# Reordering of the layer-1 matmul group (x terms before aggregate terms) on TensorE, with the PE schedule around it, and earlier window-start reads on SP

A Trainium2 kernel in raw Bass, reviewed for correctness before it was run.

## The reference

~~~python
import numpy as np
import jax
import jax.numpy as jnp
def _softmax(x, axis=-1):
    return jax.nn.softmax(x, axis=axis)
def _gelu(x):
    return jax.nn.gelu(x, approximate=True)
def _silu(x):
    return jax.nn.silu(x)
def _sigmoid(x):
    return jax.nn.sigmoid(x)
def _layernorm(x, axis=-1, eps=1e-05):
    m = jnp.mean(x, axis=axis, keepdims=True)
    v = jnp.var(x, axis=axis, keepdims=True)
    return (x - m) / jnp.sqrt(v + eps)
def _scatter_add(tgt, idx, src, axis=0):
    return tgt.at[idx].add(src)
def _segment_sum(src, seg, n):
    return jax.ops.segment_sum(src, seg, n)
kernel_name = 'mk_gnn_resnorm_d1_gnn_r64_1c26e5'
def setup_inputs(seed: int=0):
    np.random.seed(seed)
    _w = jnp.asarray
    def _rec_inputs():
        import jax
        import jax.numpy as jnp
        _gk = jax.random.key(seed)
        x = -0.0005121 + 1.001 * jax.random.normal(jax.random.fold_in(_gk, 1), (50000, 64), jnp.float32)
        src = jax.random.randint(jax.random.fold_in(_gk, 2), (25000,), 0, 50000, jnp.int32)
        dst = jax.random.randint(jax.random.fold_in(_gk, 3), (25000,), 0, 50000, jnp.int32)
        _o = jnp.argsort(dst, stable=True)
        src = src[_o]
        dst = dst[_o]
        edge_attr_64 = -9.77346e-05 + 0.999888 * jax.random.normal(jax.random.fold_in(_gk, 12), (25000, 64), jnp.float32)
        return (x, src, dst, edge_attr_64)
    x, src, dst, edge_attr_64 = _rec_inputs()
    def _L0_gnn_setup():
        import jax, jax.numpy as jnp
        import numpy as np
        N_NODES = 50000
        key = jax.random.key(seed)
        ks = jax.random.split(key, 8)
        d = 64
        n_edges = 12500
        h = 256
        in_dim = 3 * d
        return {'node_feat': jax.random.normal(ks[0], (N_NODES, d), dtype=jnp.float32), 'edge_feat': jax.random.normal(ks[1], (n_edges, d), dtype=jnp.float32), 'senders': jax.random.randint(ks[2], (n_edges,), 0, N_NODES, dtype=jnp.int32), 'receivers': jax.random.randint(ks[3], (n_edges,), 0, N_NODES, dtype=jnp.int32), 'W1': jax.random.normal(ks[4], (in_dim, h), dtype=jnp.float32) * (1.0 / np.sqrt(in_dim)), 'b1': jnp.zeros((h,), dtype=jnp.float32), 'W2': jax.random.normal(ks[5], (h, d), dtype=jnp.float32) * (1.0 / np.sqrt(h)), 'b2': jnp.zeros((d,), dtype=jnp.float32)}
    _L0_gnn_all = _L0_gnn_setup()
    _L0_gnn_in = {k: v for k, v in _L0_gnn_all.items() if k in ('W1', 'b1', 'W2', 'b2')}
    del _L0_gnn_all
    return {'x': x, 'src': src, 'dst': dst, 'edge_attr_64': edge_attr_64, 'L0_gnn_W1': _L0_gnn_in['W1'], 'L0_gnn_b1': _L0_gnn_in['b1'], 'L0_gnn_W2': _L0_gnn_in['W2'], 'L0_gnn_b2': _L0_gnn_in['b2']}
def reference(x, src, dst, edge_attr_64, L0_gnn_W1, L0_gnn_b1, L0_gnn_W2, L0_gnn_b2):
    import jax
    import jax.numpy as jnp
    def _L0_gnn_ref(node_feat, edge_feat, senders, receivers, W1, b1, W2, b2):
        import jax, jax.numpy as jnp
        import numpy as np
        N_NODES = 50000
        in_agg = jax.ops.segment_sum(edge_feat, receivers, num_segments=N_NODES)
        out_agg = jax.ops.segment_sum(edge_feat, senders, num_segments=N_NODES)
        upd_in = jnp.concatenate([in_agg, out_agg, node_feat], axis=1)
        hcat = jax.nn.relu(upd_in @ W1 + b1)
        return hcat @ W2 + b2
    x = _layernorm(x + _L0_gnn_ref(x, edge_attr_64, src, dst, L0_gnn_W1, L0_gnn_b1, L0_gnn_W2, L0_gnn_b2), axis=-1)
    return x
_drawn_inputs = setup_inputs
def setup_inputs(seed=0):
    import zlib
    import numpy as np
    out = dict(_drawn_inputs(seed))
    spreads = {'L0_gnn_b1': (0.0, 0.1), 'L0_gnn_b2': (0.0, 0.1)}
    factors = {}
    for name, (base, spread) in spreads.items():
        noise = np.random.default_rng([zlib.crc32(name.encode()), seed]).standard_normal(out[name].shape)
        drawn = base * np.exp(spread * noise) if base else spread * noise
        out[name] = jnp.asarray(drawn.astype(out[name].dtype))
    for name, factor in factors.items():
        out[name] = (out[name] * factor).astype(out[name].dtype)
    return out
~~~

## The kernel before

This version passed the check below.

Parts that the change does not touch are left out, as marked.

~~~python
import concourse.bass as bass
from concourse import mybir
from contextlib import ExitStack
ALU = mybir.AluOpType
ACT = mybir.ActivationFunctionType
F32 = mybir.dt.float32
F16 = mybir.dt.float16
I32 = mybir.dt.int32
AX_X = mybir.AxisListType.X
P = 128
D = 64
H = 256
N_NODES = 50000
N_EDGES = 25000
MACRO = 4 * P
MACROS = 98
N_PAD = MACROS * MACRO
BINS = N_PAD // P
ET = -(-N_EDGES // P)
E_PAD = ET * P
ROW = D + 2
TRASH = N_PAD
EPS = 1e-5
STEP = 14
PAIRS = STEP // 2
STEPS = ET // STEP
HALVES = [(0, 6), (6, STEP)]
BC = BINS // 4
PART = 3 * STEP
CUTS = [0] + [STEP + c for c in range(0, ET - STEP, PART)] + [ET]
PARTS = list(zip(CUTS[:-1], CUTS[1:]))
LOAD_PARTS = len(PARTS)
BAND = 32
BANDS = P // BAND
BAND_DMAS = 4
ROOM = [(0, 2, 1), (2, 6, 2), (6, 9, 3), (9, STEPS, BANDS)]
INIT_PARTS = 7
INIT_TILES = BINS // INIT_PARTS
FULL = 1 << 17
def gnn_kernel(nc, x, x_cols, src, dst, dst_next, edge, w1, b1, w2, b2, out):
    in_rows = nc.dram_tensor("in_rows", [N_PAD + P, ROW], F32)
    out_rows = nc.dram_tensor("out_rows", [N_PAD + P, ROW], F32)
    tables = [out_rows, in_rows]
    with ExitStack() as ctx:
        def sb(name, shape, dt=F32):
            return ctx.enter_context(nc.sbuf_tensor(name, shape, dt))
        def psum(name, shape, dt=F32):
            return ctx.enter_context(nc.psum_tensor(name, shape, dt))
        def sem(name):
            return ctx.enter_context(nc.semaphore(name))
        ident = sb("ident", [P, P])
        earlier = sb("earlier", [P, P])
        iota_row = sb("iota_row", [P, P])
        w_agg = sb("w_agg", [P, H])
        w_x = sb("w_x", [P, H])
        w_2 = sb("w_2", [P, 2, D])
        b_1 = sb("b_1", [P, 2])
# ... lines 58 to 93 left out
        unfit = sb("unfit", [1, 1], I32)
        window_start = sb("window_start", [1, BINS], I32)
        edge_part = [sb(f"edge_part{n}", [P, PART * D]) for n in range(2)]
        init = sb("init", [P, INIT_TILES, ROW])
# ... lines 98 to 110 left out
        hot = [[sb(f"hot{j}{b}", [P, 4, P]) for b in range(2)] for j in range(2)]
        agg_T = [sb(f"agg_T{b}", [P, MACRO]) for b in range(2)]
        x_T = [sb(f"x_T{b}", [P, MACRO // 2]) for b in range(2)]
        hid = [sb(f"hid{b}", [P, 2, MACRO]) for b in range(2)]
        xb = [sb(f"xb{b}", [P, 4, D]) for b in range(2)]
# ... lines 116 to 122 left out
        mean = [sb(f"mean{b}", [P, 4]) for b in range(2)]
        var_d = [sb(f"var_d{b}", [P, 4]) for b in range(2)]
        std = [sb(f"std{b}", [P, 4]) for b in range(2)]
        shift = [sb(f"shift{b}", [P, 4]) for b in range(2)]
        rstd = [sb(f"rstd{b}", [P, 4]) for b in range(2)]
        y_t = [sb(f"y_t{b}", [P, 4, D]) for b in range(2)]
        ps_agg = [psum(f"ps_agg{b}", [P, MACRO]) for b in range(2)]
        ps_hid = [psum(f"ps_hid{b}", [P, 2, MACRO]) for b in range(2)]
        ps_yT = psum("ps_yT", [P, MACRO])
        ps_y = psum("ps_y", [P, 4, P])
        ps_rank = [ps_yT, ps_y[:].rearrange("p j n -> p (j n)")]
        weights_in = sem("weights_in")
        ends_in = sem("ends_in")
        edges_in = [sem(f"edges_in{n}") for n in range(LOAD_PARTS)]
        zeros_made = sem("zeros_made")
        band_zeroed = [sem(f"band_zeroed{band}") for band in range(BANDS)]
        packed_ready = sem("packed_ready")
        edges_packed = sem("edges_packed")
        in_stored = sem("in_stored")
        prep_chain = sem("prep_chain")
        triangles = sem("triangles")
        hot_made = sem("hot_made")
        ranked = sem("ranked")
        pair_counted = sem("pair_counted")
        rank_read = sem("rank_read")
        slot_chain = sem("slot_chain")
        slots_made = sem("slots_made")
        rows_hot = sem("rows_hot")
        rows_picked = sem("rows_picked")
        start_chain = sem("start_chain")
        starts_turned = sem("starts_turned")
        staged = sem("staged")
        slot_made = sem("slot_made")
        scatters_begun = sem("scatters_begun")
        scattered = [sem(f"scattered{i}") for i in range(STEP)]
        worst_ready = sem("worst_ready")
        worst_turned = sem("worst_turned")
        verdict_chain = sem("verdict_chain")
        unfit_ready = sem("unfit_ready")
        tables_ready = sem("tables_ready")
        in_rows_new = sem("in_rows_new")
        consts = sem("consts")
        init_made = sem("init_made")
        table_settled = [sem("out_settled"), sem("in_settled")]
        idx_wide_ready = [sem(f"idx_wide_ready{j}") for j in range(2)]
        idx_row_ready = [sem(f"idx_row_ready{j}") for j in range(2)]
        same_ready = [sem(f"same_ready{j}") for j in range(2)]
        dup_chain = [sem(f"dup_chain{j}") for j in range(2)]
        additions_begun = sem("additions_begun")
        sums_ready = [sem(f"sums_ready{j}") for j in range(2)]
        stage_ready = [sem(f"stage_ready{j}") for j in range(2)]
        x_in = [sem(f"x_in{b}") for b in range(2)]
        out_rows_in = [sem(f"out_rows_in{b}") for b in range(2)]
        in_rows_in = [sem(f"in_rows_in{b}") for b in range(2)]
        local_ready = sem("local_ready")
        out_hot_ready = sem("out_hot_ready")
        agg_ready = sem("agg_ready")
        agg_copied = sem("agg_copied")
        hid_crossed = sem("hid_crossed")
        hid_ready = sem("hid_ready")
        relu_done = sem("relu_done")
        yT_ready = sem("yT_ready")
        yT_copied = sem("yT_copied")
        y_ready = sem("y_ready")
        part_added = sem("part_added")
        xb_ready = sem("xb_ready")
        res_ready = sem("res_ready")
        stats_ready = sem("stats_ready")
        mv_chain = sem("mv_chain")
        mv_ready = sem("mv_ready")
        std_ready = sem("std_ready")
        rstd_ready = sem("rstd_ready")
        shift_ready = sem("shift_ready")
        y_done = sem("y_done")
        stored = [sem(f"stored{b}") for b in range(2)]
        INIT = (INIT_PARTS + 1) * 16
        HALF = MACROS // 2
        block = ctx.enter_context(nc.Block())
        @block.sync
        def _(sp):
            for k, e in enumerate((src, dst, dst_next)):
                sp.dma_start(ends_i[:, k, :], e.rearrange("(p t) -> p t", p=P)).then_inc(ends_in, 16)
            edge_parts = edge.rearrange("(p t) d -> p (t d)", p=P)
            def load_edges(n):
                lo, hi = PARTS[n]
                if n >= 2:
                    sp.wait_ge(edges_packed, n - 1)
                sp.dma_start(edge_part[n % 2][:, 0:(hi - lo) * D], edge_parts[:, lo * D:hi * D]).then_inc(edges_in[n], 16)
            load_edges(0)
            sp.wait_ge(band_zeroed[0], BAND_DMAS * 16)
            load_edges(1)
            sp.dma_start(w_agg[:], w1[0:P, :]).then_inc(weights_in, 16)
            for half in range(2):
                sp.dma_start(w_x[half * D:(half + 1) * D, :], w1[P:P + D, :]).then_inc(weights_in, 16)
            sp.dma_start(w_2[:], w2.rearrange("(c p) d -> p c d", p=P)).then_inc(weights_in, 16)
            with nc.allow_non_contiguous_dma(reason="256 values"):
                sp.dma_start(b_1[:], b1.rearrange("(c p) -> p c", p=P)).then_inc(weights_in, 16)
            sp.dma_start(b_2[:], b2.rearrange("(o d) -> o d", o=1).to_broadcast([P, D])).then_inc(weights_in, 16)
            sp.wait_ge(packed_ready, 2)
            in_parts = in_rows[0:E_PAD, :].rearrange("(p t) d -> p (t d)", p=P)
            for n, (lo, hi) in enumerate(PARTS):
                sp.wait_ge(edges_packed, n + 1)
                if n:
                    sp.wait_ge(scattered[0], (hi // STEP - 1) * 16)
                sp.dma_start(in_parts[:, lo * ROW:hi * ROW], packed_rows[:, lo * ROW:hi * ROW]).then_inc(in_stored, 16)
                if n + 2 < LOAD_PARTS:
                    load_edges(n + 2)
            sp.wait_ge(in_stored, LOAD_PARTS * 16)
            sp.wait_ge(unfit_ready, 1)
            with sp.If(sp.value_load(unfit[0:1, 0:1], min_val=0, max_val=1) > 0):
                sp.wait_ge(tables_ready, 1)
                sp.sem_inc(in_rows_new, 1)
            def load_in_rows(k, b):
                m = k * 2 + b
                starts = nc.values_load_multi_w_load_instructions(window_start[0:1, bass.ds(m * 4, 4)], engines=(mybir.EngineType.SP,), min_val=0, max_val=N_PAD - P)[1]
                for j in range(4):
                    sp.dma_start(rows_t[1][b][:, j, :], in_rows[bass.ds(starts[j], P), :]).then_inc(in_rows_in[b], 16)
            def load_out_rows(k, b):
                m = k * 2 + b
                sp.dma_start(rows_t[0][b][:].rearrange("p j d -> p (j d)"), out_rows[bass.ds(m * MACRO, MACRO), :].rearrange("(p j) d -> p (j d)", p=P)).then_inc(out_rows_in[b], 16)
            def load_rows(k, b):
                m = k * 2 + b
                sp.wait_ge(agg_ready, m - 1)
                sp.wait_ge(out_hot_ready, m - 1)
                load_out_rows(k, b)
                load_in_rows(k, b)
            load_in_rows(0, 0)
            load_in_rows(0, 1)
            sp.wait_ge(tables_ready, 1)
            load_out_rows(0, 0)
            load_out_rows(0, 1)
            load_rows(1, 0)
            load_rows(1, 1)
            with sp.Fori(2, HALF) as k:
                for b in range(2):
                    load_rows(k, b)
        @block.gpsimd
        def _(pool):
            nc.gpsimd.memset(ident[:], 0.0).then_inc(init_made, 1)
            nc.gpsimd.memset(earlier[:], 1.0).then_inc(init_made, 1)
            nc.gpsimd.memset(before[:], 1.0).then_inc(init_made, 1)
            nc.gpsimd.memset(not_before[:], 1.0).then_inc(init_made, 1)
            nc.gpsimd.memset(ones[:], 1.0).then_inc(triangles, 1)
            nc.gpsimd.iota(tile_first[:], [[P, BINS]], base=0, channel_multiplier=0, allow_small_or_imprecise_dtypes=True).then_inc(triangles, 1)
            nc.gpsimd.iota(tile_first_col[:], [[BC * P, 4]], base=0, channel_multiplier=P, allow_small_or_imprecise_dtypes=True).then_inc(triangles, 1)
            nc.gpsimd.memset(row_length[:], float(ET)).then_inc(triangles, 1)
            nc.gpsimd.memset(one_col[:], 1.0).then_inc(triangles, 1)
            nc.gpsimd.iota(bin_iota[:], [[1, BINS]], base=0, channel_multiplier=0, allow_small_or_imprecise_dtypes=True).then_inc(triangles, 1)
            pool.wait_ge(init_made, 4)
            nc.gpsimd.affine_select(out=before[:], in_=before[:], compare_op=ALU.is_gt, fill=0.0, base=0, pattern=[[1, P]], channel_multiplier=-1).then_inc(triangles, 1)
            nc.gpsimd.affine_select(out=not_before[:], in_=not_before[:], compare_op=ALU.is_ge, fill=0.0, base=0, pattern=[[-1, P]], channel_multiplier=1).then_inc(triangles, 1)
            nc.gpsimd.affine_select(out=ident[:], in_=ident[:], compare_op=ALU.not_equal, fill=1.0, base=0, pattern=[[-1, P]], channel_multiplier=1).then_inc(consts, 1)
            nc.gpsimd.affine_select(out=earlier[:], in_=earlier[:], compare_op=ALU.is_gt, fill=0.0, base=0, pattern=[[-1, P]], channel_multiplier=1).then_inc(consts, 1)
            nc.gpsimd.memset(eps[:], EPS).then_inc(consts, 1)
            nc.gpsimd.memset(stage[0][:], 0.0).then_inc(consts, 1)
            nc.gpsimd.memset(stage[1][:], 0.0).then_inc(consts, 1)
            nc.gpsimd.iota(iota_row[:], [[1, P]], base=0, channel_multiplier=0, allow_small_or_imprecise_dtypes=True).then_inc(consts, 1)
            for b in range(2):
                nc.gpsimd.iota(base[b][:], [[P, 4]], base=b * MACRO, channel_multiplier=0, allow_small_or_imprecise_dtypes=True).then_inc(consts, 1)
            nc.gpsimd.iota(trash_row[:], [[0, 1]], base=TRASH, channel_multiplier=1, allow_small_or_imprecise_dtypes=True).then_inc(consts, 1)
            def scatter(u, i):
                t = u * STEP + i
                pool.wait_ge(staged, t + 1)
                pool.wait_ge(slot_made, t + 1)
                pool.sem_inc(scatters_begun, 1)
                nc.gpsimd.indirect_dma_start(
                    out=out_rows[:, :], out_offset=bass.IndirectOffsetOnAxis(ap=slot[i][:], axis=0),
                    in_=staged_rows[i][:], in_offset=None, bounds_check=N_PAD - 1, oob_is_err=False).then_inc(scattered[i], 16)
            for first, end, bands in ROOM:
                for band in range(bands):
                    pool.wait_ge(band_zeroed[band], BAND_DMAS * 16)
                with pool.Fori(first, end) as u:
                    for i in range(STEP):
                        scatter(u, i)
            for i in range(STEP):
                pool.wait_ge(scattered[i], 16 * STEPS)
            pool.wait_ge(in_stored, LOAD_PARTS * 16)
            def add_all():
                nc.gpsimd.memset(init[:], 0.0).then_inc(init_made, 1)
                pool.wait_ge(init_made, 5)
                nc.gpsimd.iota(init[:, :, D:D + 1], [[0, INIT_TILES]], base=0, channel_multiplier=1, allow_small_or_imprecise_dtypes=True).then_inc(init_made, 1)
                nc.gpsimd.iota(window_start[:], [[P, BINS]], base=0, channel_multiplier=0).then_inc(init_made, 1)
                for q in range(INIT_PARTS):
                    lo = q * INIT_TILES * P
                    if q:
                        for j in range(2):
                            pool.wait_ge(table_settled[j], 16 * q)
                    nc.gpsimd.iota(init[:, :, D + 1:D + 2], [[P, INIT_TILES]], base=lo, channel_multiplier=1, allow_small_or_imprecise_dtypes=True).then_inc(init_made, 1)
                    pool.wait_ge(init_made, 8 + q)
                    rows = slice(lo, lo + INIT_TILES * P)
                    pool.dma_start(tables[0][rows, :].rearrange("(m p j) d -> p m (j d)", p=P, j=4), init[:].rearrange("p (m j) d -> p m (j d)", j=4)).then_inc(table_settled[0], 16)
                    pool.dma_start(tables[1][rows, :].rearrange("(c p) d -> p c d", p=P), init[:]).then_inc(table_settled[1], 16)
                for j in range(2):
                    pool.dma_start(tables[j][TRASH:TRASH + P, :], init[:, 0, :]).then_inc(table_settled[j], 16)
                with pool.Fori(0, ET) as t:
                    for j in range(2):
# ... lines 319 to 322 left out
                        nc.gpsimd.indirect_dma_start(
                            out=tables[j][:, :], out_offset=bass.IndirectOffsetOnAxis(ap=row_index[j][:], axis=0),
                            in_=stage[j][:], in_offset=None, compute_op=ALU.add).then_inc(table_settled[j], 16)
                for j in range(2):
                    pool.wait_ge(table_settled[j], INIT + 16 * ET)
            pool.wait_ge(unfit_ready, 1)
            with pool.If(pool.value_load(unfit[0:1, 0:1], min_val=0, max_val=1) > 0):
                add_all()
            pool.sem_inc(tables_ready, 1)
            pool.wait_ge(weights_in, 6 * 16)
            def step(k, b, first=False):
                m = k * 2 + b
                pool.wait_ge(x_in[b], k * 32 + 32)
                if not first:
                    pool.wait_ge(res_ready, m - 1)
# ... lines 338 to 344 left out
        def _(dve):
# ... lines 346 to 363 left out
            AHEAD = 3
            def bin_hots(u, q, first=False):
                if not first:
                    dve.wait_ge(pair_counted, (u - 1) * PAIRS + q + 1)
                for i in (2 * q, 2 * q + 1):
                    t = u * STEP + i
                    nc.vector.tensor_scalar(bin_hot[i][:], bin_iota[:], bins[:, bass.ds(t, 1)], None, ALU.is_equal).then_inc(hot_made, 1)
            def read_ranks(u, q, first=False):
                for i in (2 * q, 2 * q + 1):
                    t = u * STEP + i
# ... lines 374 to 378 left out
                    nc.vector.tensor_tensor_reduce(out=bin_junk[i % 4][:], in0=ps_rank[i % 2][:, 0:BINS], in1=bin_hot[i][:], scale=1.0, scalar=0.0, op0=ALU.mult, op1=ALU.add, accum_out=rank[:, i:i + 1]).then_inc(rank_read, 1)
            def place(u, q, bands, first=False):
                for half, (lo, hi) in enumerate(HALVES):
                    if hi != 2 * q + 2:
                        continue
                    cols = slice(lo, hi)
                    n = u * 2 + half
                    dve.wait_ge(rank_read, u * STEP + hi)
                    if not first:
# ... lines 388 to 391 left out
                    dve.wait_ge(slot_chain, n * 2 + 2)
                    nc.vector.tensor_tensor(slots[:, bass.ds(u * STEP + lo, hi - lo)], placed[:, cols], bin_base[:, bass.ds(u * STEP + lo, hi - lo)], ALU.add).then_inc(slots_made, 1)
            for q in range(AHEAD):
                bin_hots(0, q, True)
# ... lines 396 to 419 left out
            for c in range(4):
                dve.wait_ge(rows_picked, c + 1)
                nc.vector.tensor_scalar(smaller[:, c, :], ps_hid[c // 2][0:BC, c % 2, 0:ET], tile_first_col[:, c:c + 1], None, ALU.is_lt).then_inc(start_chain, 1)
            dve.wait_ge(start_chain, 4)
            nc.vector.tensor_reduce(smaller_count[:], smaller[:], AX_X, ALU.add).then_inc(start_chain, 1)
            dve.wait_ge(start_chain, 5)
            for c in range(4):
                bank = ps_hid[c // 2][0:BC, c % 2, :]
                nc.vector.scalar_tensor_tensor(out=start_col[:, c:c + 1], in0=smaller_count[:, c:c + 1], scalar=bank[:, ET:ET + 1], in1=bank[:, ET + 1:ET + 2], op0=ALU.mult, op1=ALU.add).then_inc(start_chain, 1)
            dve.wait_ge(starts_turned, 1)
            nc.vector.tensor_copy(first_edge[0:1, 0:BINS], ps_agg[0][0:1, 0:BINS]).then_inc(verdict_chain, 1)
            dve.wait_ge(verdict_chain, 2)
            nc.vector.tensor_tensor(sizes[:], first_edge[0:1, 1:BINS + 1], first_edge[0:1, 0:BINS], ALU.subtract).then_inc(verdict_chain, 1)
            nc.vector.tensor_scalar(window_start[:], first_edge[0:1, 0:BINS], float(E_PAD - P), None, ALU.min).then_inc(verdict_chain, 1)
            dve.wait_ge(verdict_chain, 4)
            nc.vector.tensor_reduce(verdict[:, 0:1], sizes[:], AX_X, ALU.max).then_inc(verdict_chain, 1)
# ... lines 436 to 441 left out
            dve.wait_ge(worst_turned, 1)
            nc.vector.tensor_reduce(verdict[:, 1:2], ps_hid[0][0:1, 0, 0:P], AX_X, ALU.max).then_inc(verdict_chain, 1)
            dve.wait_ge(verdict_chain, 8)
            nc.vector.scalar_tensor_tensor(out=verdict[:, 2:3], in0=verdict[:, 0:1], scalar=float(-P), in1=verdict[:, 1:2], op0=ALU.add, op1=ALU.max).then_inc(verdict_chain, 1)
            dve.wait_ge(verdict_chain, 9)
            nc.vector.tensor_scalar(unfit[:], verdict[:, 2:3], 0.0, None, ALU.is_gt).then_inc(unfit_ready, 1)
            def add_all():
# ... lines 449 to 452 left out
                with dve.Fori(0, ET) as t:
                    for j in range(2):
                        nc.vector.tensor_copy(idx_wide[j][:], table_row[j][:, bass.ds(t, 1)].to_broadcast([P, P])).then_inc(idx_wide_ready[j], 1)
                    for j in range(2):
                        dve.wait_ge(idx_row_ready[j], t + 1)
                        nc.vector.tensor_scalar(same[j][:], ps_hid[j][:, 0, 0:P], idx_wide[j][:, 0:1], None, ALU.is_equal).then_inc(same_ready[j], 1)
                        dve.wait_ge(same_ready[j], t + 1)
                        nc.vector.tensor_tensor_reduce(out=junk[:], in0=same[j][:], in1=earlier[:], scale=1.0, scalar=0.0, op0=ALU.mult, op1=ALU.add, accum_out=dup[j][:, 0:1]).then_inc(dup_chain[j], 1)
# ... lines 461 to 467 left out
            dve.wait_ge(unfit_ready, 1)
            with dve.If(dve.value_load(unfit[0:1, 0:1], min_val=0, max_val=1) > 0):
                add_all()
            dve.wait_ge(consts, 9)
            def in_hots(k, b, first=False):
                m = k * 2 + b
                dve.wait_ge(in_rows_in[b], k * 64 + 64)
# ... lines 475 to 486 left out
            def agg_copy(k, b):
                m = k * 2 + b
                dve.wait_ge(agg_ready, m + 1)
                nc.vector.tensor_copy(agg_T[b][:], ps_agg[b][:]).then_inc(agg_copied, 1)
            def norm(k, b, first=False):
                m = k * 2 + b
                dve.wait_ge(y_ready, m + 1)
# ... lines 494 to 510 left out
                nc.vector.tensor_tensor(var_d[b][:], both[b][:, :, 1], apart_sq[b][:], ALU.add).then_inc(mv_ready, 1)
            def scales(k, b, first=False):
                m = k * 2 + b
                dve.wait_ge(std_ready, m + 1)
# ... lines 515 to 551 left out
        def _(act):
            act.wait_ge(zeros_made, 1)
            slots_of = out_rows[0:N_PAD, :].rearrange("(m s) d -> m (s d)", s=MACRO)
            def clear(band):
                for q in range(BAND_DMAS):
# ... lines 557 to 560 left out
            act.wait_ge(packed_ready, 2)
            def stage_rows(u, i, first=False):
                t = u * STEP + i
                if not first:
                    act.wait_ge(scattered[i], u * 16)
                nc.scalar.copy(staged_rows[i][:], packed[:, bass.ds(t, 1), :].rearrange("p o d -> p (o d)")).then_inc(staged, 1)
                act.wait_ge(slots_made, u * 2 + (1 if i < HALVES[0][1] else 2))
                nc.scalar.copy(slot[i][:], slots[:, bass.ds(t, 1)]).then_inc(slot_made, 1)
            for n, (lo, hi) in enumerate(PARTS):
                if 0 < n < BANDS:
# ... lines 571 to 581 left out
            def add_all():
                with act.Fori(0, ET) as t:
                    for j in range(2):
                        act.wait_ge(sums_ready[j], t + 1)
                        act.wait_ge(table_settled[j], t * 16 + INIT)
                        nc.scalar.copy(stage[j][:, 0:D], ps_hid[j][:, 1, 0:D]).then_inc(stage_ready[j], 1)
            act.wait_ge(unfit_ready, 1)
            with act.If(act.value_load(unfit[0:1, 0:1], min_val=0, max_val=1) > 0):
                add_all()
            act.wait_ge(consts, 9)
            act.wait_ge(weights_in, 6 * 16)
            def load_x(k, b, first=False):
                m = k * 2 + b
                if not first:
                    act.wait_ge(hid_ready, m - 1)
                    act.wait_ge(xb_ready, m - 1)
                act.dma_start(x_T[b][:], x_cols[:, bass.ds(m * (MACRO // 2), MACRO // 2)]).then_inc(x_in[b], 16)
                act.dma_start(x_t[b][:].rearrange("p j d -> p (j d)"), x[bass.ds(m * MACRO, MACRO), :].rearrange("(p j) d -> p (j d)", p=P)).then_inc(x_in[b], 16)
            def relu(k, b):
                m = k * 2 + b
                act.wait_ge(hid_ready, m + 1)
                for c in range(2):
                    last = nc.scalar.activation(hid[b][:, c, :], ps_hid[b][:, c, :], ACT.Relu, bias=b_1[:, c:c + 1])
                last.then_inc(relu_done, 1)
            def stds(k, b):
                m = k * 2 + b
                act.wait_ge(mv_ready, m + 1)
                nc.scalar.activation(std[b][:], var_d[b][:], ACT.Sqrt, bias=eps[:], scale=1.0 / D).then_inc(std_ready, 1)
            def finish(k, b, first=False):
                m = k * 2 + b
                act.wait_ge(shift_ready, m + 1)
# ... lines 613 to 617 left out
            def store(k, b):
                m = k * 2 + b
                act.wait_ge(y_done, m + 1)
                act.dma_start(out[bass.ds(m * MACRO, MACRO), :].rearrange("(p j) d -> p (j d)", p=P), y_t[b][:].rearrange("p j d -> p (j d)")).then_inc(stored[b], 16)
            def y_copy(k, b):
                m = k * 2 + b
# ... lines 624 to 668 left out
            for b in range(2):
                act.wait_ge(stored[b], 16 * HALF)
        @block.tensor
        def _(pe):
            def count(bank, lhsT, rhs, start=False):
                return nc.tensor.matmul(bank, lhsT, rhs, start=start, stop=True, skip_group_check=True)
            def rank_pair(u, q, first=False):
                even, odd = 2 * q, 2 * q + 1
                t = u * STEP + even
                pe.wait_ge(hot_made, t + 2)
                count(ps_rank[0][:, 0:BINS], before[:], bin_hot[even][:], first).then_inc(ranked, 1)
                count(ps_rank[1][:, 0:BINS], ones[:], bin_hot[even][:], first)
                count(ps_rank[1][:, 0:BINS], before[:], bin_hot[odd][:]).then_inc(ranked, 1)
                pe.wait_ge(rank_read, t + 1)
                count(ps_rank[0][:, 0:BINS], not_before[:], bin_hot[even][:])
                count(ps_rank[0][:, 0:BINS], ones[:], bin_hot[odd][:])
                pe.wait_ge(rank_read, t + 2)
                count(ps_rank[1][:, 0:BINS], not_before[:], bin_hot[odd][:]).then_inc(pair_counted, 1)
            pe.wait_ge(triangles, 8)
            pe.wait_ge(consts, 9)
            for q in range(PAIRS):
                rank_pair(0, q, q == 0)
            with pe.Fori(1, STEPS) as u:
                for q in range(PAIRS):
                    rank_pair(u, q)
            pe.wait_ge(rows_hot, 2)
            for c in range(4):
                bank = ps_hid[c // 2][0:BC, c % 2, :]
                tiles = slice(c * BC, (c + 1) * BC)
                nc.tensor.matmul(bank[:, 0:ET], row_hot[:, tiles], ends[:, 1, :], start=True, stop=True)
                nc.tensor.matmul(bank[:, ET:ET + 1], row_hot[:, tiles], one_col[:], start=True, stop=True)
                nc.tensor.matmul(bank[:, ET + 1:ET + 2], next_below[:, tiles], row_length[:], start=True, stop=True).then_inc(rows_picked, 1)
            pe.wait_ge(start_chain, 9)
            for c in range(4):
                last = nc.tensor.matmul(ps_agg[0][0:1, c * BC:(c + 1) * BC], start_col[:, c:c + 1], ident[0:BC, 0:BC], start=True, stop=True)
            last.then_inc(starts_turned, 1)
            pe.wait_ge(worst_ready, 1)
            nc.tensor.transpose(ps_hid[0][:, 0, 0:P], worst_wide[:], ident[:]).then_inc(worst_turned, 1)
            def add_all():
                pe.wait_ge(edges_packed, LOAD_PARTS)
                with pe.Fori(0, ET) as t:
                    for j in range(2):
                        pe.wait_ge(idx_wide_ready[j], t + 1)
                        nc.tensor.transpose(ps_hid[j][:, 0, 0:P], idx_wide[j][:], ident[:]).then_inc(idx_row_ready[j], 1)
                    for j in range(2):
                        pe.wait_ge(same_ready[j], t + 1)
                        nc.tensor.matmul(ps_hid[j][:, 1, 0:D], same[j][:], packed[:, bass.ds(t, 1), 0:D].rearrange("p o d -> p (o d)"), start=True, stop=True).then_inc(sums_ready[j], 1)
                    for j in range(2):
                        pe.wait_ge(stage_ready[j], t + 1)
            pe.wait_ge(unfit_ready, 1)
            with pe.If(pe.value_load(unfit[0:1, 0:1], min_val=0, max_val=1) > 0):
                add_all()
            pe.wait_ge(weights_in, 6 * 16)
            def gather(k, b, first=False):
                m = k * 2 + b
                pe.wait_ge(out_hot_ready, m + 1)
                if not first:
                    pe.wait_ge(agg_copied, m - 1)
                for j in range(4):
                    for side in range(2):
                        half = slice(D, P) if side == 0 else slice(0, D)
                        mm = nc.tensor.matmul(ps_agg[b][half, j * P:(j + 1) * P], rows_t[side][b][:, j, 0:D], hot[side][b][:, j, :], start=True, stop=True)
                mm.then_inc(agg_ready, 1)
            def agg_part(b, c):
                nc.tensor.matmul(ps_hid[b][:, c, :], w_agg[:, c * P:(c + 1) * P], agg_T[b][:], start=True, stop=False)
            def x_part(b, c, half, stop):
                rows = slice(half * D, (half + 1) * D)
                tiles = ps_hid[b][:, c, half * (MACRO // 2):(half + 1) * (MACRO // 2)]
                return nc.tensor.matmul(tiles, w_x[rows, c * P:(c + 1) * P], x_T[b][rows], start=False, stop=stop)
            def layer1_start(k, b):
                m = k * 2 + b
                pe.wait_ge(agg_copied, m + 1)
                pe.wait_ge(x_in[b], k * 32 + 32)
                agg_part(b, 0)
                agg_part(b, 1)
                x_part(b, 0, 0, False)
                x_part(b, 1, 1, False).then_inc(hid_crossed, 1)
            def layer1_end(k, b):
                m = k * 2 + b
                pe.wait_ge(hid_crossed, m + 1)
                x_part(b, 1, 0, True)
                x_part(b, 0, 1, True).then_inc(hid_ready, 1)
            def layer2(k, b, first=False):
                m = k * 2 + b
                pe.wait_ge(relu_done, m + 1)
                if not first:
                    pe.wait_ge(yT_copied, m)
                for c in range(2):
                    mm = nc.tensor.matmul(ps_yT[c * D:(c + 1) * D, :], w_2[:, c, :], hid[b][:, c, :], start=True, stop=True)
                mm.then_inc(yT_ready, 1)
            def turn_y(k, b, first=False):
                m = k * 2 + b
                pe.wait_ge(yT_copied, m + 1)
                if not first:
                    pe.wait_ge(res_ready, m)
                by_four = y_T[b][:].rearrange("p (n j) -> p n j", j=4)
                for j in range(4):
                    mm = nc.tensor.transpose(ps_y[:, j, :], by_four[:, :, j], ident[:])
                mm.then_inc(y_ready, 1)
            gather(0, 0, True)
            gather(0, 1, True)
            layer1_start(0, 0)
            layer1_end(0, 0)
            for b in range(2):
                gather(1, b)
                layer1_start(b, 1 - b)
                layer2(0, b, b == 0)
                layer1_end(b, 1 - b)
                turn_y(0, b, b == 0)
            with pe.Fori(2, HALF) as k:
                for b in range(2):
                    gather(k, b)
                    layer1_start(k - 1 + b, 1 - b)
                    layer2(k - 1, b)
                    layer1_end(k - 1 + b, 1 - b)
                    turn_y(k - 1, b)
            layer1_start(HALF - 1, 1)
            layer2(HALF - 1, 0)
            layer1_end(HALF - 1, 1)
            turn_y(HALF - 1, 0)
            layer2(HALF - 1, 1)
            turn_y(HALF - 1, 1)
def kernel(x, src, dst, edge_attr_64, L0_gnn_W1, L0_gnn_b1, L0_gnn_W2, L0_gnn_b2):
    import numpy as np
    import concourse.bacc as bacc
    from concourse.bass_utils import run_bass_kernel_spmd
    def padded(a, rows, value):
        a = np.asarray(a)
        return np.concatenate([a, np.full((rows - a.shape[0],) + a.shape[1:], value, a.dtype)])
    x = padded(x, N_PAD, 0)
    arrays = {
        "x": x,
        "x_cols": np.ascontiguousarray(x.reshape(MACROS, 2, MACRO // 2, D).transpose(1, 3, 0, 2)).reshape(P, -1), "src": padded(src, E_PAD, N_PAD - 1), "dst": padded(dst, E_PAD, N_PAD - 1),
        "dst_next": padded(dst, E_PAD + 1, N_PAD - 1)[1:],
        "edge": padded(edge_attr_64, E_PAD, 0), "w1": np.asarray(L0_gnn_W1), "b1": np.asarray(L0_gnn_b1),
        "w2": np.asarray(L0_gnn_W2), "b2": np.asarray(L0_gnn_b2),
    }
    nc = bacc.Bacc("TRN2", target_bir_lowering=False, num_devices=1)
    args = [nc.dram_tensor(f"{n}_dram", a.shape, mybir.dt.from_np(a.dtype), kind="ExternalInput").ap() for n, a in arrays.items()]
    result = nc.dram_tensor("out_dram", (N_PAD, D), F32, kind="ExternalOutput").ap()
    gnn_kernel(nc, *args, result)
    r = run_bass_kernel_spmd(nc, [{f"{n}_dram": a for n, a in arrays.items()}], core_ids=[0])
    return r.results[0]["out_dram"][:N_NODES]
~~~

## The change

The layer-1 products that depend only on `x` are issued first, so TensorE has work while the VectorE copy of the aggregate is still pending. The aggregate product is then accumulated on top, after `turn_y` of the preceding macro, and a new semaphore `hid_begun` orders it behind the x products. The first two macros' x products move ahead of the first gathers. On SP the window starts are loaded into registers before the buffer waits, so the row DMAs can issue as soon as a buffer is free.

~~~diff
--- before.py
+++ after.py
@@ -178,8 +178,9 @@
         out_hot_ready = sem("out_hot_ready")
         agg_ready = sem("agg_ready")
         agg_copied = sem("agg_copied")
         hid_crossed = sem("hid_crossed")
+        hid_begun = sem("hid_begun")
         hid_ready = sem("hid_ready")
         relu_done = sem("relu_done")
         yT_ready = sem("yT_ready")
         yT_copied = sem("yT_copied")
@@ -231,24 +232,26 @@
             sp.wait_ge(unfit_ready, 1)
             with sp.If(sp.value_load(unfit[0:1, 0:1], min_val=0, max_val=1) > 0):
                 sp.wait_ge(tables_ready, 1)
                 sp.sem_inc(in_rows_new, 1)
-            def load_in_rows(k, b):
-                m = k * 2 + b
-                starts = nc.values_load_multi_w_load_instructions(window_start[0:1, bass.ds(m * 4, 4)], engines=(mybir.EngineType.SP,), min_val=0, max_val=N_PAD - P)[1]
+            def read_starts(k, b):
+                m = k * 2 + b
+                return nc.values_load_multi_w_load_instructions(window_start[0:1, bass.ds(m * 4, 4)], engines=(mybir.EngineType.SP,), min_val=0, max_val=N_PAD - P)[1]
+            def load_in_rows(b, starts):
                 for j in range(4):
                     sp.dma_start(rows_t[1][b][:, j, :], in_rows[bass.ds(starts[j], P), :]).then_inc(in_rows_in[b], 16)
             def load_out_rows(k, b):
                 m = k * 2 + b
                 sp.dma_start(rows_t[0][b][:].rearrange("p j d -> p (j d)"), out_rows[bass.ds(m * MACRO, MACRO), :].rearrange("(p j) d -> p (j d)", p=P)).then_inc(out_rows_in[b], 16)
             def load_rows(k, b):
                 m = k * 2 + b
+                starts = read_starts(k, b)
                 sp.wait_ge(agg_ready, m - 1)
                 sp.wait_ge(out_hot_ready, m - 1)
                 load_out_rows(k, b)
-                load_in_rows(k, b)
-            load_in_rows(0, 0)
-            load_in_rows(0, 1)
+                load_in_rows(b, starts)
+            for b in range(2):
+                load_in_rows(b, read_starts(0, b))
             sp.wait_ge(tables_ready, 1)
             load_out_rows(0, 0)
             load_out_rows(0, 1)
             load_rows(1, 0)
@@ -728,27 +731,29 @@
                     for side in range(2):
                         half = slice(D, P) if side == 0 else slice(0, D)
                         mm = nc.tensor.matmul(ps_agg[b][half, j * P:(j + 1) * P], rows_t[side][b][:, j, 0:D], hot[side][b][:, j, :], start=True, stop=True)
                 mm.then_inc(agg_ready, 1)
-            def agg_part(b, c):
-                nc.tensor.matmul(ps_hid[b][:, c, :], w_agg[:, c * P:(c + 1) * P], agg_T[b][:], start=True, stop=False)
-            def x_part(b, c, half, stop):
+            def x_part(b, c, half, start):
                 rows = slice(half * D, (half + 1) * D)
                 tiles = ps_hid[b][:, c, half * (MACRO // 2):(half + 1) * (MACRO // 2)]
-                return nc.tensor.matmul(tiles, w_x[rows, c * P:(c + 1) * P], x_T[b][rows], start=False, stop=stop)
-            def layer1_start(k, b):
+                return nc.tensor.matmul(tiles, w_x[rows, c * P:(c + 1) * P], x_T[b][rows], start=start, stop=True, skip_group_check=True)
+            def layer1_x(k, b):
+                m = k * 2 + b
+                pe.wait_ge(x_in[b], k * 32 + 32)
+                x_part(b, 0, 0, True)
+                x_part(b, 1, 1, True).then_inc(hid_crossed, 1)
+            def layer1_x_crossed(k, b):
+                m = k * 2 + b
+                pe.wait_ge(hid_crossed, m + 1)
+                x_part(b, 1, 0, False)
+                x_part(b, 0, 1, False).then_inc(hid_begun, 1)
+            def layer1_agg(k, b):
                 m = k * 2 + b
                 pe.wait_ge(agg_copied, m + 1)
-                pe.wait_ge(x_in[b], k * 32 + 32)
-                agg_part(b, 0)
-                agg_part(b, 1)
-                x_part(b, 0, 0, False)
-                x_part(b, 1, 1, False).then_inc(hid_crossed, 1)
-            def layer1_end(k, b):
-                m = k * 2 + b
-                pe.wait_ge(hid_crossed, m + 1)
-                x_part(b, 1, 0, True)
-                x_part(b, 0, 1, True).then_inc(hid_ready, 1)
+                pe.wait_ge(hid_begun, m + 1)
+                for c in range(2):
+                    mm = nc.tensor.matmul(ps_hid[b][:, c, :], w_agg[:, c * P:(c + 1) * P], agg_T[b][:], start=False, stop=True, skip_group_check=True)
+                mm.then_inc(hid_ready, 1)
             def layer2(k, b, first=False):
                 m = k * 2 + b
                 pe.wait_ge(relu_done, m + 1)
                 if not first:
@@ -764,29 +769,37 @@
                 by_four = y_T[b][:].rearrange("p (n j) -> p n j", j=4)
                 for j in range(4):
                     mm = nc.tensor.transpose(ps_y[:, j, :], by_four[:, :, j], ident[:])
                 mm.then_inc(y_ready, 1)
+            for b in range(2):
+                layer1_x(0, b)
+                layer1_x_crossed(0, b)
             gather(0, 0, True)
             gather(0, 1, True)
-            layer1_start(0, 0)
-            layer1_end(0, 0)
-            for b in range(2):
-                gather(1, b)
-                layer1_start(b, 1 - b)
-                layer2(0, b, b == 0)
-                layer1_end(b, 1 - b)
-                turn_y(0, b, b == 0)
+            layer1_agg(0, 0)
+            gather(1, 0)
+            layer2(0, 0, True)
+            turn_y(0, 0, True)
+            layer1_agg(0, 1)
+            gather(1, 1)
+            layer1_x(1, 0)
+            layer2(0, 1)
+            layer1_x_crossed(1, 0)
+            turn_y(0, 1)
+            layer1_agg(1, 0)
             with pe.Fori(2, HALF) as k:
                 for b in range(2):
                     gather(k, b)
-                    layer1_start(k - 1 + b, 1 - b)
+                    layer1_x(k - 1 + b, 1 - b)
                     layer2(k - 1, b)
-                    layer1_end(k - 1 + b, 1 - b)
+                    layer1_x_crossed(k - 1 + b, 1 - b)
                     turn_y(k - 1, b)
-            layer1_start(HALF - 1, 1)
+                    layer1_agg(k - 1 + b, 1 - b)
+            layer1_x(HALF - 1, 1)
             layer2(HALF - 1, 0)
-            layer1_end(HALF - 1, 1)
+            layer1_x_crossed(HALF - 1, 1)
             turn_y(HALF - 1, 0)
+            layer1_agg(HALF - 1, 1)
             layer2(HALF - 1, 1)
             turn_y(HALF - 1, 1)
 def kernel(x, src, dst, edge_attr_64, L0_gnn_W1, L0_gnn_b1, L0_gnn_W2, L0_gnn_b2):
     import numpy as np
~~~

## The check

The check is the build for the chip, then a run in the instruction-level simulator with its race detector on. The run must end, and the outputs must be finite and agree with the reference within bounds. The ways it can end:

A. it passes
B. a data race: two accesses to the same memory (SBUF, PSUM or DRAM) that nothing orders, a PSUM bank conflict among them
C. a semaphore race: a wait that different increments can meet, or an increment or clear that is not ordered with a wait and can change what the wait sees
D. deadlock or hang: instructions wait on each other for ever, whether the build finds the cycle, the simulator stops, or the run times out
E. NaN or inf turns up in an output or on the way
F. wrong values: finite, but they differ from the reference by more than the check allows
G. a read of memory that was never written or still holds another tile's data, or an access out of bounds
H. the build refuses the kernel: no space, an operand or instruction that the hardware rules do not allow, or a check of the builder such as low-precision accumulation
I. the chip stops the program with an error

## The review, before the run

**Written bits in `ps_hid`.** Each `ps_hid[b][:, c, :]` is 512 fp32, exactly one bank. The group now opens with `x_part(b, 0, 0, True)` in bank 0 and `x_part(b, 1, 1, True)` in bank 1. Each covers 256 columns and all 128 partitions. The PSUM page of the Trainium skill states that a starting matmul clears the bits of the whole 2 KiB bank in the quadrants it writes, and leaves the data. So `x_part(b, 1, 0, False)` and `x_part(b, 0, 1, False)` find clear bits and overwrite the stale half. The aggregate matmul with `start=False` then finds every bit set and adds. Each bank gets exactly one start per macro. A model that cleared only the written columns would give wrong values here.

**Row tiles in one bank.** The two row halves could collide if they wrote one bank together. Each concurrent pair targets different banks, and `pe.wait_ge(hid_crossed, m + 1)` separates the pairs. The full-row aggregate waits for `hid_begun`, which the last x matmul increments.

**Reuse of `ps_hid[b]`.** `layer1_x` no longer waits for `agg_copied`; the relu of macro m-2 is closed by the order on PE. In the loop, `layer1_x(k-1, 1)` follows `layer2(k-2, 1)` of the previous trip, and `layer1_x(k, 0)` follows `layer2(k-1, 0)`. Each of those `layer2` calls waited on `relu_done` for the same bank. In the prologue, `layer1_x(1, 0)` follows `layer2(0, 0, True)`. After the loop, macro 97 follows `layer2` of macro 95. The very first writes follow `pe.wait_ge(unfit_ready, 1)`, which comes after DVE's last verdict read of `ps_hid`. In `add_all`, PE waits for `same_ready` and `stage_ready`.

**Other buffers.**
- `agg_T[b]`: `agg_copy(m)` waits for gather m, and `layer1_agg(m-2)` precedes that gather in the prologue and in the loop.
- `x_T[b]`: `load_x` waits for `hid_ready` ≥ m-1. That now fires on the aggregate matmul, after all four x reads.
- `hid[b]`: `hid_ready` for m comes after `layer2(m-1)`, hence after `layer2(m-2)`.
- `y_T`, `ps_yT`, `ps_y`, `ps_agg`: their waits are unchanged.

**Counts.** `layer1_x`, `layer1_x_crossed` and `layer1_agg` each run for macros 0, 1, 2, then 2k-1 and 2k for k = 2..48 (3..96), then 97. That is 98 in order, so every `m + 1` wait matches. In the prologue `hid_begun` reaches 2 before its first wait, but one engine increments it in order. One more semaphore stays within the 256 on the core, of which some are reserved.

**SP.** `window_start` is final after `unfit_ready`, or after `tables_ready` on the fallback path. Reading it before the buffer waits is safe. Four register values live across two waits and one DMA is little pressure. Row buffers are still guarded by `agg_ready` and `out_hot_ready`.

**Builder.** `start=False, stop=True, skip_group_check=True` already appears in `count`. Operand shapes are unchanged.

**Least trusted: a cycle through ACT.** `hid_ready` of macro m+1 formerly fired before `turn_y(m)`; now it fires after it. `turn_y(m)` needs `yT_copied` ≥ m+1 and `res_ready` ≥ m. If the ACT schedule, which is not shown, ran `relu(m+1)` or a `load_x` waiting on that `hid_ready` before `y_copy(m)`, both engines would stop at macro 0. The old PE order tolerated either ACT order. However, `layer2(m)` came before `layer1_end(m+1)` there, so `yT_ready` arrived first, and `turn_y` needed the copy at once. Copy before relu is therefore the natural ACT order, and it fits the new schedule. The prologue also needs both `x_in` loads issued up front, which the `first` argument of `load_x` suggests.

**Numerics.** Only the order of an fp32 sum changes.

Chances: A 0.73, B 0.04, C 0.02, D 0.12, E 0.01, F 0.05, G 0.01, H 0.02, I 0.00.

Forecast: A

## The result

The version passed the check.

## An earlier try

An earlier version of this change gave wrong values:

~~~text
output 0 (50000, 64): relative error 2.354e-01 (under 2e-2 is asked for); farthest at (27980, 34): -0.294522225856781 for -1.6992342472076416
~~~

From that version to this one:

~~~diff
--- before.py
+++ after.py
@@ -726,32 +726,32 @@
                 m = k * 2 + b
                 pe.wait_ge(out_hot_ready, m + 1)
                 if not first:
                     pe.wait_ge(agg_copied, m - 1)
                 for j in range(4):
                     for side in range(2):
                         half = slice(D, P) if side == 0 else slice(0, D)
                         mm = nc.tensor.matmul(ps_agg[b][half, j * P:(j + 1) * P], rows_t[side][b][:, j, 0:D], hot[side][b][:, j, :], start=True, stop=True)
                 mm.then_inc(agg_ready, 1)
-            def x_part(b, c, half):
+            def x_part(b, c, half, start):
                 rows = slice(half * D, (half + 1) * D)
                 tiles = ps_hid[b][:, c, half * (MACRO // 2):(half + 1) * (MACRO // 2)]
-                return nc.tensor.matmul(tiles, w_x[rows, c * P:(c + 1) * P], x_T[b][rows], start=True, stop=True, skip_group_check=True)
+                return nc.tensor.matmul(tiles, w_x[rows, c * P:(c + 1) * P], x_T[b][rows], start=start, stop=True, skip_group_check=True)
             def layer1_x(k, b):
                 m = k * 2 + b
                 pe.wait_ge(x_in[b], k * 32 + 32)
-                x_part(b, 0, 0)
-                x_part(b, 1, 1).then_inc(hid_crossed, 1)
+                x_part(b, 0, 0, True)
+                x_part(b, 1, 1, True).then_inc(hid_crossed, 1)
             def layer1_x_crossed(k, b):
                 m = k * 2 + b
                 pe.wait_ge(hid_crossed, m + 1)
-                x_part(b, 1, 0)
-                x_part(b, 0, 1).then_inc(hid_begun, 1)
+                x_part(b, 1, 0, False)
+                x_part(b, 0, 1, False).then_inc(hid_begun, 1)
             def layer1_agg(k, b):
                 m = k * 2 + b
                 pe.wait_ge(agg_copied, m + 1)
                 pe.wait_ge(hid_begun, m + 1)
                 for c in range(2):
                     mm = nc.tensor.matmul(ps_hid[b][:, c, :], w_agg[:, c * P:(c + 1) * P], agg_T[b][:], start=False, stop=True, skip_group_check=True)
                 mm.then_inc(hid_ready, 1)
             def layer2(k, b, first=False):
                 m = k * 2 + b
@@ -772,39 +772,39 @@
                 mm.then_inc(y_ready, 1)
             for b in range(2):
                 layer1_x(0, b)
                 layer1_x_crossed(0, b)
             gather(0, 0, True)
             gather(0, 1, True)
             layer1_agg(0, 0)
             gather(1, 0)
             layer2(0, 0, True)
+            turn_y(0, 0, True)
             layer1_agg(0, 1)
-            turn_y(0, 0, True)
             gather(1, 1)
             layer1_x(1, 0)
             layer2(0, 1)
             layer1_x_crossed(1, 0)
+            turn_y(0, 1)
             layer1_agg(1, 0)
-            turn_y(0, 1)
             with pe.Fori(2, HALF) as k:
                 for b in range(2):
                     gather(k, b)
                     layer1_x(k - 1 + b, 1 - b)
                     layer2(k - 1, b)
                     layer1_x_crossed(k - 1 + b, 1 - b)
+                    turn_y(k - 1, b)
                     layer1_agg(k - 1 + b, 1 - b)
-                    turn_y(k - 1, b)
             layer1_x(HALF - 1, 1)
             layer2(HALF - 1, 0)
             layer1_x_crossed(HALF - 1, 1)
+            turn_y(HALF - 1, 0)
             layer1_agg(HALF - 1, 1)
-            turn_y(HALF - 1, 0)
             layer2(HALF - 1, 1)
             turn_y(HALF - 1, 1)
 def kernel(x, src, dst, edge_attr_64, L0_gnn_W1, L0_gnn_b1, L0_gnn_W2, L0_gnn_b2):
     import numpy as np
     import concourse.bacc as bacc
     from concourse.bass_utils import run_bass_kernel_spmd
     def padded(a, rows, value):
         a = np.asarray(a)
         return np.concatenate([a, np.full((rows - a.shape[0],) + a.shape[1:], value, a.dtype)])
~~~

## Why

**Written bits, the place that decides.** `ps_hid[b][:, c, :]` is 512 fp32, one bank. Four half-row x matmuls write two banks, each matmul 256 columns. Then the aggregate matmuls add with `start=False` over all 512 columns of each bank. The first x matmul of each bank carries the start: `x_part(b, 0, 0, True)` and `x_part(b, 1, 1, True)`. The second does not: `x_part(b, 1, 0, False)` and `x_part(b, 0, 1, False)`.

The skill's PSUM page says that a starting matmul clears the written bits of the whole 2 KiB bank in its quadrants and leaves the data. So in bank 0 the start on columns 0:256 also clears columns 256:512. The second x matmul then overwrites the stale half and sets its bits. The aggregate finds all 512 bits set and adds.

The earlier try shows the slip. All four x matmuls had `start=True`. In bank 0 the second start, on columns 256:512, cleared the bits of 0:256. The aggregate then overwrote 0:256, and the x term there was lost. In bank 1 the order is reversed, so columns 256:512 lost theirs. Every node thus lost the x term in 128 of its 256 hidden units. The values stayed finite, and the tool reported a relative error of 2.354e-01. `skip_group_check=True` was on those matmuls.

The passing run also speaks for the whole-bank clear. If only the written columns were cleared, `x_part(b, 0, 1, False)` would add to sums left by macro m-2.

The step between the two versions also moved `layer1_agg` behind `turn_y`. The two share no buffer, and their waits are unchanged, so that move does not explain wrong values. No run changes the flags alone.

**Row tiles in one bank.** Each pair of half-row matmuls writes two different banks. `pe.wait_ge(hid_crossed, m + 1)` parts the pairs, and `pe.wait_ge(hid_begun, m + 1)` parts the last pair from the full-row aggregate. Dropping the `hid_crossed` wait would leave two row tiles in one bank with no wait between them (not run). For `hid_begun` the need is less clear: the kernel before issued the full-row `agg_part` and then `x_part(b, 0, 0, False)` into one bank with no wait between them, and it passed.

**Reuse of `ps_hid[b]`.** The old first writer of the bank waited for `agg_copied`; `layer1_x` waits only for `x_in`. The relu of macro m-2 is closed by PE order, as it was before the change: `layer2` of m-2 waits for `relu_done` and stands before `layer1_x` of m. In the prologue `layer2(0, 0, True)` stands before `layer1_x(1, 0)`. Placing `layer1_x` before that `layer2` would overwrite a bank that ACT may still be reading (not run).

**Reuse of `agg_T[b]`.** `layer1_agg` of m-2 stands before `gather` of m, and `agg_copy` of m waits for that gather through `agg_ready`. Moving the aggregate behind the next gather of its buffer would free `agg_T[b]` too early (not run).

**Counts.** Each of the three layer-1 pieces runs for macros 0, 1, 2, then 3 to 96 in the loop, then 97. That is 98 in order, so each `m + 1` wait is met by its own macro.

**Progress.** `hid_ready` of macro m+1 now comes after `turn_y` of m. ACT's schedule is left out above, but this run ended, so no cycle closes there. The earlier try gave output with the aggregate before `turn_y`, so both orders finish.

Not settled: whether `hid_crossed` and `hid_begun` are both needed, and whether these inputs took the `add_all` branch.

## On a chip

The result depends on a start clearing the whole bank's written bits, which the skill's PSUM page reports as measured on trn2, with no error raised when a kernel gets it wrong. Nothing shown is a run of this kernel on a chip, so its timing and the real overlap of the half-row matmuls stay open.

## The review in hindsight

The forecast was right. The deciding step was "Each bank gets exactly one start per macro.", together with following the bits through both halves of each bank. The earlier try broke exactly that count, with two starts per bank, and gave finite wrong values.

The review's remark that a model clearing only the written columns would go wrong here also holds, and the pass speaks against such a model.

It named the order of `turn_y` and the aggregate on PE against ACT as the least trusted place and put 0.12 on a hang. ACT's order is left out above, so the doubt could not be closed by a line, and the argument about the natural order was reasonable. The run closed it.

The largest share of the remaining doubt went to the schedule, while wrong values got 0.05. For this version that is fair, since the bits had been worked through. As a guide to where this kind of rewrite goes wrong, the start flags are what explains the wrong values of the earlier try, though no run changed them alone.

## What to carry to other kernels

When an accumulation is reordered so that several partial-width matmuls open a bank, count the starts per bank and 32-partition quadrant and not per column range: one in each bank and quadrant written, on the first matmul issued there. A second start in the same bank and quadrant clears the bits of the columns already written, and the next accumulating matmul onto those columns overwrites them, which with `skip_group_check=True` on the matmuls, as here, gives wrong sums and no error. After moving the first writer of a bank ahead of a wait it used to follow, find the line that still orders it behind the bank's last reader.
